# A change to a kernel

A Trainium2 kernel in Tile for eight cores. Each change is traced through the code before it is run; then its result is given, and at the end why.

## The inputs

From the reference program:

~~~python
kernel_name = 'mk_xattn_seq_d1_seqx_r4_1e631f'
~~~

The reference program's inputs, by name, type and shape, before any split over the cores:

~~~text
x: bfloat16 [32, 256, 256]
ctx_768: bfloat16 [32, 256, 192]
L0_xattn_ln1_g: bfloat16 [256]
L0_xattn_ln1_b: bfloat16 [256]
L0_xattn_ln2_g: bfloat16 [256]
L0_xattn_ln2_b: bfloat16 [256]
L0_xattn_ln3_g: bfloat16 [256]
L0_xattn_ln3_b: bfloat16 [256]
L0_xattn_sa_wq: bfloat16 [256, 1024]
L0_xattn_sa_wk: bfloat16 [256, 1024]
L0_xattn_sa_wv: bfloat16 [256, 1024]
L0_xattn_sa_wo: bfloat16 [1024, 256]
L0_xattn_sa_bo: bfloat16 [256]
L0_xattn_ca_wq: bfloat16 [256, 1024]
L0_xattn_ca_wk: bfloat16 [192, 1024]
L0_xattn_ca_wv: bfloat16 [192, 1024]
L0_xattn_ca_wo: bfloat16 [1024, 256]
L0_xattn_ca_bo: bfloat16 [256]
L0_xattn_ff_w1: bfloat16 [256, 2048]
L0_xattn_ff_b1: bfloat16 [2048]
L0_xattn_ff_w2: bfloat16 [1024, 256]
L0_xattn_ff_b2: bfloat16 [256]
~~~

## The kernel

This version passes the check below.

~~~python
import concourse.bass as bass
import concourse.tile as tile
from concourse import mybir
from concourse.masks import make_identity
BF = mybir.dt.bfloat16
F32 = mybir.dt.float32
ACTF = mybir.ActivationFunctionType
OP = mybir.AluOpType
AX = mybir.AxisListType
NB = 4
P = 128
GROUPS = [list(range(8))]
def input_shard_spec():
    s = (("core_a", "core_b", "hbm"), None, None)
    return {"x": s, "ctx_768": s}
def kernel(tc, ins, outs):
    nc = tc.nc
    I = {k.replace("L0_xattn_", ""): v for k, v in ins.items()}
    out = outs[0]
    V, A, T, G = nc.vector, nc.scalar, nc.tensor, nc.gpsimd
    out_v = out[:, :, :].rearrange("(r b) (p i) d -> b p r (i d)", b=NB, i=2)
    from contextlib import ExitStack
    with ExitStack() as es:
        const = es.enter_context(tc.sbuf_pool(name="const", bufs=1))
        work = es.enter_context(tc.sbuf_pool(name="work", bufs=2))
        ptp = es.enter_context(tc.sbuf_pool(name="ptp", bufs=4))
        ps_s = es.enter_context(tc.psum_pool(name="ps_s", bufs=2))
        ps_o = es.enter_context(tc.psum_pool(name="ps_o", bufs=2))
        ps_m = es.enter_context(tc.psum_pool(name="ps_m", bufs=2))
        xin = [const.tile([P, 2, 256], BF, name=f"xin{b}") for b in range(NB)]
        cin = [const.tile([P, 2, 192], BF, name=f"cin{b}") for b in range(NB)]
        def load_x(b):
            nc.sync.dma_start(out=xin[b][:], in_=I["x"][b].rearrange("(p i) d -> p i d", i=2))
        def load_c(b):
            nc.sync.dma_start(out=cin[b][:], in_=I["ctx_768"][b].rearrange("(p i) d -> p i d", i=2))
        def wload(name, kp, eng):
            w = I[name]
            K, N = w.shape
            t = const.tile([kp, K // kp, N], BF, name="w_" + name)
            eng.dma_start(out=t[:], in_=w[:, :].rearrange("(k p) n -> p k n", p=kp))
            return t
        load_x(0)
        vec = const.tile([28, P], BF, name="vec")
        for n, nm in enumerate(["ln1_g", "ln1_b", "ln2_g", "ln2_b", "ln3_g", "ln3_b"]):
            A.dma_start(out=vec[2 * n : 2 * n + 2, :], in_=I[nm][:].rearrange("(k p) -> k p", p=P))
        A.dma_start(out=vec[12:28, :], in_=I["ff_b1"][:].rearrange("(k p) -> k p", p=P))
        wq = wload("sa_wq", P, nc.sync)
        wk = wload("sa_wk", P, A)
        wv = wload("sa_wv", P, nc.sync)
        load_c(0)
        load_x(1)
        bob = {}
        for nm in ("sa_bo", "ca_bo", "ff_b2"):
            t = const.tile([P, 256], BF, name="b_" + nm)
            nc.sync.dma_start(out=t[:], in_=I[nm][:].partition_broadcast(P))
            bob[nm] = t
        wo = wload("sa_wo", P, nc.sync)
        cwk = wload("ca_wk", 96, A)
        cwv = wload("ca_wv", 96, nc.sync)
        cwq = wload("ca_wq", P, A)
        cwo = wload("ca_wo", P, nc.sync)
        w1 = wload("ff_w1", P, A)
        w2 = wload("ff_w2", P, nc.sync)
        for b in range(1, NB):
            load_c(b)
            if b > 1:
                load_x(b)
        ident = const.tile([P, P], BF, name="ident")
        make_identity(nc, ident[:])
        cols = const.tile([P, 28], F32, name="cols")
        pv = ps_m.tile([P, 28], BF, name="pm")
        T.transpose(pv[:], vec[:], ident[:28, :28])
        V.tensor_copy(cols[:], pv[:])
        mhalf = const.tile([P, 2], F32, name="mhalf")
        G.memset(mhalf[:], -0.5)
        vaug = {}
        for w in ("s", "c"):
            for n in range(2):
                t = const.tile([P, 2, 16, 65], BF, name=f"vaug{w}{n}")
                G.memset(t[:, :, :, 64:65], 1.0)
                vaug[w, n] = t
        rz = const.tile([P, 2, NB, 2, 16], F32, name="rz")
        def layernorm_T(x, gi, tag):
            st = work.tile([P, 2, 6], F32, name="st")
            mv = work.tile([P, 2, 2], F32, name="mv")
            for i in range(2):
                V.bn_stats(st[:, i, :], x[:, i, :])
                V.bn_aggr(mv[:, i, :], st[:, i, :])
            rs = work.tile([P, 2], F32, name="rs")
            G.tensor_scalar_add(rs[:], mv[:, :, 1], 1e-5)
            G.tensor_tensor(rs[:], rs[:], mhalf[:], op=OP.pow)
            xn = work.tile([P, 2, 256], BF, name="xn")
            for i in range(2):
                V.tensor_scalar(xn[:, i, :], x[:, i, :], mv[:, i, 0:1], rs[:, i : i + 1], op0=OP.subtract, op1=OP.mult)
            pt = ps_m.tile([P, 2, 256], BF, name="pm")
            for k in range(2):
                for i in range(2):
                    T.transpose(pt[:, k, i * P : (i + 1) * P], xn[:, i, k * P : (k + 1) * P], ident[:])
            hT = work.tile([P, 2, 256], BF, name="hT" + tag)
            for k in range(2):
                V.tensor_scalar(hT[:, k, :], pt[:, k, :], cols[:, gi + k : gi + k + 1], cols[:, gi + 2 + k : gi + 3 + k], op0=OP.mult, op1=OP.add)
            return hT
        def proj_T(w, hT, name, kp, evac):
            t = work.tile([P, 8, 256], BF, name=name)
            for m2 in range(4):
                ps = ps_m.tile([P, 2, 256], F32, name="pm")
                for j in range(2):
                    m = 2 * m2 + j
                    for k in range(2):
                        T.matmul(ps[:, j, :], lhsT=w[:, k, m * P : (m + 1) * P], rhs=hT[:kp, k, :], start=k == 0, stop=k == 1)
                evac(t[:, 2 * m2 : 2 * m2 + 2, :], ps[:])
            return t
        def proj_V(w, hT, t, kp, evac):
            for i in range(2):
                for n in range(2):
                    ps = ps_m.tile([P, 8, 64], F32, name="pm")
                    for k in range(2):
                        T.matmul(ps[:].rearrange("p a b -> p (a b)"), lhsT=hT[:kp, k, i * P : (i + 1) * P], rhs=w[:, k, n * 512 : (n + 1) * 512], start=k == 0, stop=k == 1)
                    evac(t[:, i, n * 8 : (n + 1) * 8, 0:64], ps[:])
        def dve(o, i):
            V.tensor_copy(o, i)
        def act(o, i):
            A.copy(o, i)
        def attention(a, b, qT, kT, va):
            osb = work.tile([P, 2, 1024], BF, name="osb")
            oT = work.tile([P, 8, 256], BF, name="oT")
            for g in range(4):
                po = [ps_o.tile([P, 4, 65], F32, name="po") for _ in range(2)]
                for mm in range(2):
                    m = 2 * g + mm
                    ps = ps_s.tile([P, 2, 2, 256], F32, name="ps")
                    for jt in range(2):
                        for h in range(2):
                            T.matmul(ps[:, h, jt, :], lhsT=kT[h * 64 : h * 64 + 64, m, jt * P : (jt + 1) * P], rhs=qT[h * 64 : h * 64 + 64, m, :], start=True, stop=True)
                    pT = ptp.tile([P, 2, 2, 256], BF, name="pT")
                    A.activation(pT[:], ps[:], ACTF.Exp, scale=0.125)
                    for i in range(2):
                        for h in range(2):
                            for jt in range(2):
                                T.matmul(po[i][:, 2 * mm + h, :], lhsT=pT[:, h, jt, i * P : (i + 1) * P], rhs=va[:, jt, 2 * m + h, :], start=jt == 0, stop=jt == 1)
                for i in range(2):
                    r = rz[:, a, b, i, 4 * g : 4 * g + 4]
                    V.reciprocal(r, po[i][:, :, 64])
                    V.tensor_tensor(osb[:, i, g * 256 : (g + 1) * 256].rearrange("p (h d) -> p h d", d=64), po[i][:, :, 0:64], r.unsqueeze(2).to_broadcast([P, 4, 64]), op=OP.mult)
                if g % 2 == 1:
                    hf = g // 2
                    pt = ps_m.tile([P, 4, 256], BF, name="pm")
                    for m4 in range(4):
                        for i in range(2):
                            T.transpose(pt[:, m4, i * P : (i + 1) * P], osb[:, i, (hf * 4 + m4) * P : (hf * 4 + m4 + 1) * P], ident[:])
                    V.tensor_copy(oT[:, hf * 4 : hf * 4 + 4, :], pt[:])
            return oT
        def out_proj(aT, w, res, name, dt):
            ps = ps_m.tile([P, 2, 256], F32, name="pm")
            for i in range(2):
                for m in range(8):
                    T.matmul(ps[:, i, :], lhsT=aT[:, m, i * P : (i + 1) * P], rhs=w[:, m, :], start=m == 0, stop=m == 7)
            y = work.tile([P, 2, 256], dt, name=name)
            V.tensor_tensor(y[:], ps[:], res[:], op=OP.add)
            return y
        def add_bias(x, bias, name, dt):
            t = work.tile([P, 2, 256], dt, name=name)
            for i in range(2):
                G.tensor_tensor(t[:, i, :], x[:, i, :], bias[:], op=OP.add)
            return t
        every = [const.tile([P, 8, 512], BF, name=f"every{b}") for b in range(NB)]
        for b in range(NB):
            x0 = xin[b]
            hT = layernorm_T(x0, 0, "1")
            xb = add_bias(x0, bob["sa_bo"], "xb0", F32)
            qT = proj_T(wq, hT, "qT", P, dve)
            kT = proj_T(wk, hT, "kT", P, act)
            va = vaug["s", b % 2]
            proj_V(wv, hT, va, P, act)
            oT = attention(0, b, qT, kT, va)
            x1 = out_proj(oT, wo, xb, "x1", F32)
            ptc = ps_m.tile([96, 2, 256], BF, name="pm")
            for k in range(2):
                for i in range(2):
                    T.transpose(ptc[:, k, i * P : (i + 1) * P], cin[b][:, i, k * 96 : (k + 1) * 96], ident[:])
            cT = work.tile([96, 2, 256], BF, name="cT")
            V.tensor_copy(cT[:], ptc[:])
            ckT = proj_T(cwk, cT, "ckT", 96, act)
            cva = vaug["c", b % 2]
            proj_V(cwv, cT, cva, 96, act)
            hT = layernorm_T(x1, 4, "2")
            xb = add_bias(x1, bob["ca_bo"], "xb1", F32)
            cqT = proj_T(cwq, hT, "cqT", P, dve)
            oT = attention(1, b, cqT, ckT, cva)
            x2 = out_proj(oT, cwo, xb, "x2", F32)
            hT = layernorm_T(x2, 8, "3")
            xb = add_bias(x2, bob["ff_b2"], "xb2", F32)
            gT = work.tile([P, 8, 256], BF, name="gT")
            for m in range(8):
                pg = ps_m.tile([P, 2, 256], F32, name="pm")
                for j, mm in enumerate((m + 8, m)):
                    for k in range(2):
                        T.matmul(pg[:, j, :], lhsT=w1[:, k, mm * P : (mm + 1) * P], rhs=hT[:, k, :], start=k == 0, stop=k == 1)
                ge = ptp.tile([P, 256], BF, name="ge")
                A.activation(ge[:], pg[:, 0, :], ACTF.Gelu, bias=cols[:, 12 + 8 + m : 13 + 8 + m])
                V.scalar_tensor_tensor(gT[:, m, :], pg[:, 1, :], cols[:, 12 + m : 13 + m], ge[:], op0=OP.add, op1=OP.mult)
            y = out_proj(gT, w2, xb, "y", BF)
            with tc.collective(replica_groups=GROUPS, shared_outs=[every[b][:]], sems=1) as cc:
                (recv,) = cc.sems
                inc = cc.remote_dma_broadcast_einops(every[b][:], y[:].rearrange("p i d -> p (i d)"), remote_sem=recv, repeat="R p f -> S p R f")
                cc.wait_inc(recv, inc, acquire=[every[b][:]])
            nc.sync.dma_start(out=out_v[b], in_=every[b][:])
~~~

## The check

Each version is built for the chip and then run in the instruction-level simulator with its race detector on. The run must end, and the outputs must be finite and agree with the reference within bounds. A version can fail by a data race, a semaphore race, a deadlock, NaN or inf, wrong values, a read of memory that it has not written, or a refusal by the build. The simulator fills memory that was never written with NaN and refuses most reads of bytes that still belong to an earlier tile. Tile gives a tile its slot at its first write; tiles of one tag take their slots in the order in which the code first writes them, while other ready work may be reordered; a deadlock over slots is found when the kernel is built.

## Change 1, to the kernel above

~~~diff
--- before.py
+++ after.py
@@ -6,7 +6,7 @@
 F32 = mybir.dt.float32
 ACTF = mybir.ActivationFunctionType
 OP = mybir.AluOpType
-AX = mybir.AxisListType
+ET = mybir.EngineType
 NB = 4
 P = 128
 GROUPS = [list(range(8))]
@@ -24,184 +24,299 @@
         const = es.enter_context(tc.sbuf_pool(name="const", bufs=1))
         work = es.enter_context(tc.sbuf_pool(name="work", bufs=2))
         ptp = es.enter_context(tc.sbuf_pool(name="ptp", bufs=4))
+        keep = es.enter_context(tc.sbuf_pool(name="keep", bufs=NB))
         ps_s = es.enter_context(tc.psum_pool(name="ps_s", bufs=2))
         ps_o = es.enter_context(tc.psum_pool(name="ps_o", bufs=2))
         ps_m = es.enter_context(tc.psum_pool(name="ps_m", bufs=2))
-        xin = [const.tile([P, 2, 256], BF, name=f"xin{b}") for b in range(NB)]
-        cin = [const.tile([P, 2, 192], BF, name=f"cin{b}") for b in range(NB)]
-        def load_x(b):
-            nc.sync.dma_start(out=xin[b][:], in_=I["x"][b].rearrange("(p i) d -> p i d", i=2))
-        def load_c(b):
-            nc.sync.dma_start(out=cin[b][:], in_=I["ctx_768"][b].rearrange("(p i) d -> p i d", i=2))
+        xin = const.tile([P, NB, 2, 256], BF, name="xin")
+        cin = const.tile([P, NB, 2, 192], BF, name="cin")
+        x_v = I["x"][:, :, :].rearrange("b (p i) d -> p b (i d)", i=2)
+        c_v = I["ctx_768"][:, :, :].rearrange("b (p i) d -> p b (i d)", i=2)
+        def load_x(a, z):
+            nc.sync.dma_start(out=xin[:, a:z].rearrange("p b i d -> p b (i d)"), in_=x_v[:, a:z])
         def wload(name, kp, eng):
             w = I[name]
             K, N = w.shape
             t = const.tile([kp, K // kp, N], BF, name="w_" + name)
             eng.dma_start(out=t[:], in_=w[:, :].rearrange("(k p) n -> p k n", p=kp))
             return t
-        load_x(0)
-        vec = const.tile([28, P], BF, name="vec")
-        for n, nm in enumerate(["ln1_g", "ln1_b", "ln2_g", "ln2_b", "ln3_g", "ln3_b"]):
-            A.dma_start(out=vec[2 * n : 2 * n + 2, :], in_=I[nm][:].rearrange("(k p) -> k p", p=P))
-        A.dma_start(out=vec[12:28, :], in_=I["ff_b1"][:].rearrange("(k p) -> k p", p=P))
+        vec1 = const.tile([4, P], BF, name="vec1")
+        vec2 = const.tile([24, P], BF, name="vec2")
+        def load_vec(dst, nm):
+            A.dma_start(out=dst, in_=I[nm][:].rearrange("(k p) -> k p", p=P))
+        load_x(0, 1)
+        load_vec(vec1[0:2, :], "ln1_g")
         wq = wload("sa_wq", P, nc.sync)
-        wk = wload("sa_wk", P, A)
+        load_vec(vec1[2:4, :], "ln1_b")
+        wk = wload("sa_wk", P, nc.sync)
         wv = wload("sa_wv", P, nc.sync)
-        load_c(0)
-        load_x(1)
+        load_x(1, 4)
+        nc.sync.dma_start(out=cin[:].rearrange("p b i d -> p b (i d)"), in_=c_v)
         bob = {}
-        for nm in ("sa_bo", "ca_bo", "ff_b2"):
+        def load_bias(nm):
             t = const.tile([P, 256], BF, name="b_" + nm)
-            nc.sync.dma_start(out=t[:], in_=I[nm][:].partition_broadcast(P))
+            A.dma_start(out=t[:], in_=I[nm][:].partition_broadcast(P))
             bob[nm] = t
+        load_bias("sa_bo")
+        cwk = wload("ca_wk", 96, nc.sync)
+        cwv = wload("ca_wv", 96, nc.sync)
         wo = wload("sa_wo", P, nc.sync)
-        cwk = wload("ca_wk", 96, A)
-        cwv = wload("ca_wv", 96, nc.sync)
-        cwq = wload("ca_wq", P, A)
+        load_vec(vec2[0:2, :], "ln2_g")
+        load_vec(vec2[2:4, :], "ln2_b")
+        cwq = wload("ca_wq", P, nc.sync)
+        load_bias("ca_bo")
         cwo = wload("ca_wo", P, nc.sync)
-        w1 = wload("ff_w1", P, A)
+        load_vec(vec2[4:6, :], "ln3_g")
+        load_vec(vec2[6:8, :], "ln3_b")
+        load_vec(vec2[8:24, :], "ff_b1")
+        load_bias("ff_b2")
+        w1 = wload("ff_w1", P, nc.sync)
         w2 = wload("ff_w2", P, nc.sync)
-        for b in range(1, NB):
-            load_c(b)
-            if b > 1:
-                load_x(b)
         ident = const.tile([P, P], BF, name="ident")
         make_identity(nc, ident[:])
-        cols = const.tile([P, 28], F32, name="cols")
-        pv = ps_m.tile([P, 28], BF, name="pm")
-        T.transpose(pv[:], vec[:], ident[:28, :28])
-        V.tensor_copy(cols[:], pv[:])
         mhalf = const.tile([P, 2], F32, name="mhalf")
         G.memset(mhalf[:], -0.5)
+        cols1 = const.tile([P, 4], F32, name="cols1")
+        cols2 = const.tile([P, 24], F32, name="cols2")
         vaug = {}
         for w in ("s", "c"):
             for n in range(2):
                 t = const.tile([P, 2, 16, 65], BF, name=f"vaug{w}{n}")
                 G.memset(t[:, :, :, 64:65], 1.0)
                 vaug[w, n] = t
-        rz = const.tile([P, 2, NB, 2, 16], F32, name="rz")
-        def layernorm_T(x, gi, tag):
+        rz = const.tile([P, 2, NB, 4, 2, 4], F32, name="rz")
+        every = [const.tile([P, 8, 512], BF, name=f"every{b}") for b in range(2)]
+        S = [dict() for _ in range(NB)]
+        def vec_cols(dst, src, n):
+            pv = ps_m.tile([P, 24], BF, name="pm")
+            T.transpose(pv[:, :n], src[:], ident[:n, :n])
+            V.tensor_copy(dst[:], pv[:, :n])
+        def ln_stats(x, name):
             st = work.tile([P, 2, 6], F32, name="st")
             mv = work.tile([P, 2, 2], F32, name="mv")
             for i in range(2):
                 V.bn_stats(st[:, i, :], x[:, i, :])
+            for i in range(2):
                 V.bn_aggr(mv[:, i, :], st[:, i, :])
             rs = work.tile([P, 2], F32, name="rs")
             G.tensor_scalar_add(rs[:], mv[:, :, 1], 1e-5)
             G.tensor_tensor(rs[:], rs[:], mhalf[:], op=OP.pow)
-            xn = work.tile([P, 2, 256], BF, name="xn")
+            xn = keep.tile([P, 2, 256], BF, name=name)
             for i in range(2):
                 V.tensor_scalar(xn[:, i, :], x[:, i, :], mv[:, i, 0:1], rs[:, i : i + 1], op0=OP.subtract, op1=OP.mult)
+            return xn
+        def ln_T(xn, c, gi, tag):
             pt = ps_m.tile([P, 2, 256], BF, name="pm")
             for k in range(2):
                 for i in range(2):
                     T.transpose(pt[:, k, i * P : (i + 1) * P], xn[:, i, k * P : (k + 1) * P], ident[:])
             hT = work.tile([P, 2, 256], BF, name="hT" + tag)
             for k in range(2):
-                V.tensor_scalar(hT[:, k, :], pt[:, k, :], cols[:, gi + k : gi + k + 1], cols[:, gi + 2 + k : gi + 3 + k], op0=OP.mult, op1=OP.add)
+                V.tensor_scalar(hT[:, k, :], pt[:, k, :], c[:, gi + k : gi + k + 1], c[:, gi + 2 + k : gi + 3 + k], op0=OP.mult, op1=OP.add)
             return hT
-        def proj_T(w, hT, name, kp, evac):
-            t = work.tile([P, 8, 256], BF, name=name)
-            for m2 in range(4):
+        def evac(eng, o, i):
+            if eng == "a":
+                A.copy(o, i)
+            else:
+                V.tensor_copy(o, i)
+        def add_bias(x, bias, name, nb):
+            t = keep.tile([P, 2, 256], F32, name=name, bufs=nb)
+            for i in range(2):
+                G.tensor_tensor(t[:, i, :], x[:, i, :], bias[:], op=OP.add)
+            return t
+        def c_projT(b, key, src, w, kp, c, eng):
+            def f():
+                hT = S[b][src]
                 ps = ps_m.tile([P, 2, 256], F32, name="pm")
                 for j in range(2):
-                    m = 2 * m2 + j
+                    m = 2 * c + j
                     for k in range(2):
                         T.matmul(ps[:, j, :], lhsT=w[:, k, m * P : (m + 1) * P], rhs=hT[:kp, k, :], start=k == 0, stop=k == 1)
-                evac(t[:, 2 * m2 : 2 * m2 + 2, :], ps[:])
-            return t
-        def proj_V(w, hT, t, kp, evac):
-            for i in range(2):
-                for n in range(2):
-                    ps = ps_m.tile([P, 8, 64], F32, name="pm")
-                    for k in range(2):
-                        T.matmul(ps[:].rearrange("p a b -> p (a b)"), lhsT=hT[:kp, k, i * P : (i + 1) * P], rhs=w[:, k, n * 512 : (n + 1) * 512], start=k == 0, stop=k == 1)
-                    evac(t[:, i, n * 8 : (n + 1) * 8, 0:64], ps[:])
-        def dve(o, i):
-            V.tensor_copy(o, i)
-        def act(o, i):
-            A.copy(o, i)
-        def attention(a, b, qT, kT, va):
-            osb = work.tile([P, 2, 1024], BF, name="osb")
-            oT = work.tile([P, 8, 256], BF, name="oT")
-            for g in range(4):
-                po = [ps_o.tile([P, 4, 65], F32, name="po") for _ in range(2)]
-                for mm in range(2):
-                    m = 2 * g + mm
-                    ps = ps_s.tile([P, 2, 2, 256], F32, name="ps")
-                    for jt in range(2):
-                        for h in range(2):
-                            T.matmul(ps[:, h, jt, :], lhsT=kT[h * 64 : h * 64 + 64, m, jt * P : (jt + 1) * P], rhs=qT[h * 64 : h * 64 + 64, m, :], start=True, stop=True)
-                    pT = ptp.tile([P, 2, 2, 256], BF, name="pT")
-                    A.activation(pT[:], ps[:], ACTF.Exp, scale=0.125)
+                t = work.tile([P, 2, 256], BF, name=f"{key}{c}")
+                evac(eng, t[:], ps[:])
+                S[b][key, c] = t
+            return (2, f)
+        def c_projV(b, a, src, w, kp, i, n, eng):
+            def f():
+                hT = S[b][src]
+                t = vaug[a, b % 2]
+                ps = ps_m.tile([P, 8, 64], F32, name="pm")
+                for k in range(2):
+                    T.matmul(ps[:].rearrange("p a b -> p (a b)"), lhsT=hT[:kp, k, i * P : (i + 1) * P], rhs=w[:, k, n * 512 : (n + 1) * 512], start=k == 0, stop=k == 1)
+                evac(eng, t[:, i, n * 8 : (n + 1) * 8, 0:64], ps[:])
+            return (2, f)
+        def c_ln1(b):
+            def f():
+                x = xin[:, b]
+                S[b]["xn1"] = ln_stats(x, "xn1")
+                S[b]["xb0"] = add_bias(x, bob["sa_bo"], "xb0", 4)
+            return (0, f)
+        def c_lnT(b, src, dst, c, gi):
+            def f():
+                S[b][dst] = ln_T(S[b][src], c, gi, dst)
+            return (1.2, f)
+        def c_ctxT(b):
+            def f():
+                ptc = ps_m.tile([96, 2, 256], BF, name="pm")
+                for k in range(2):
                     for i in range(2):
-                        for h in range(2):
-                            for jt in range(2):
-                                T.matmul(po[i][:, 2 * mm + h, :], lhsT=pT[:, h, jt, i * P : (i + 1) * P], rhs=va[:, jt, 2 * m + h, :], start=jt == 0, stop=jt == 1)
-                for i in range(2):
-                    r = rz[:, a, b, i, 4 * g : 4 * g + 4]
-                    V.reciprocal(r, po[i][:, :, 64])
-                    V.tensor_tensor(osb[:, i, g * 256 : (g + 1) * 256].rearrange("p (h d) -> p h d", d=64), po[i][:, :, 0:64], r.unsqueeze(2).to_broadcast([P, 4, 64]), op=OP.mult)
-                if g % 2 == 1:
-                    hf = g // 2
-                    pt = ps_m.tile([P, 4, 256], BF, name="pm")
-                    for m4 in range(4):
-                        for i in range(2):
-                            T.transpose(pt[:, m4, i * P : (i + 1) * P], osb[:, i, (hf * 4 + m4) * P : (hf * 4 + m4 + 1) * P], ident[:])
-                    V.tensor_copy(oT[:, hf * 4 : hf * 4 + 4, :], pt[:])
-            return oT
-        def out_proj(aT, w, res, name, dt):
+                        T.transpose(ptc[:, k, i * P : (i + 1) * P], cin[:, b, i, k * 96 : (k + 1) * 96], ident[:])
+                cT = work.tile([96, 2, 256], BF, name="cT")
+                V.tensor_copy(cT[:], ptc[:])
+                S[b]["cT"] = cT
+            return (1.2, f)
+        def c_oT(a, b, g):
+            def f():
+                osb = S[b]["osb", a, g]
+                pt = ps_m.tile([P, 2, 256], BF, name="pm")
+                for m in range(2):
+                    for i in range(2):
+                        T.transpose(pt[:, m, i * P : (i + 1) * P], osb[:, i, m * P : (m + 1) * P], ident[:])
+                t = work.tile([P, 2, 256], BF, name=f"oT{g}")
+                V.tensor_copy(t[:], pt[:])
+                S[b]["oT", a, g] = t
+            return (1.0, f)
+        def mm_out(b, lhs, w, res, name, dt):
             ps = ps_m.tile([P, 2, 256], F32, name="pm")
             for i in range(2):
                 for m in range(8):
-                    T.matmul(ps[:, i, :], lhsT=aT[:, m, i * P : (i + 1) * P], rhs=w[:, m, :], start=m == 0, stop=m == 7)
+                    T.matmul(ps[:, i, :], lhsT=lhs(m)[:, i * P : (i + 1) * P], rhs=w[:, m, :], start=m == 0, stop=m == 7)
             y = work.tile([P, 2, 256], dt, name=name)
-            V.tensor_tensor(y[:], ps[:], res[:], op=OP.add)
+            V.tensor_tensor(y[:], ps[:], S[b][res][:], op=OP.add)
             return y
-        def add_bias(x, bias, name, dt):
-            t = work.tile([P, 2, 256], dt, name=name)
-            for i in range(2):
-                G.tensor_tensor(t[:, i, :], x[:, i, :], bias[:], op=OP.add)
-            return t
-        every = [const.tile([P, 8, 512], BF, name=f"every{b}") for b in range(NB)]
-        for b in range(NB):
-            x0 = xin[b]
-            hT = layernorm_T(x0, 0, "1")
-            xb = add_bias(x0, bob["sa_bo"], "xb0", F32)
-            qT = proj_T(wq, hT, "qT", P, dve)
-            kT = proj_T(wk, hT, "kT", P, act)
-            va = vaug["s", b % 2]
-            proj_V(wv, hT, va, P, act)
-            oT = attention(0, b, qT, kT, va)
-            x1 = out_proj(oT, wo, xb, "x1", F32)
-            ptc = ps_m.tile([96, 2, 256], BF, name="pm")
-            for k in range(2):
-                for i in range(2):
-                    T.transpose(ptc[:, k, i * P : (i + 1) * P], cin[b][:, i, k * 96 : (k + 1) * 96], ident[:])
-            cT = work.tile([96, 2, 256], BF, name="cT")
-            V.tensor_copy(cT[:], ptc[:])
-            ckT = proj_T(cwk, cT, "ckT", 96, act)
-            cva = vaug["c", b % 2]
-            proj_V(cwv, cT, cva, 96, act)
-            hT = layernorm_T(x1, 4, "2")
-            xb = add_bias(x1, bob["ca_bo"], "xb1", F32)
-            cqT = proj_T(cwq, hT, "cqT", P, dve)
-            oT = attention(1, b, cqT, ckT, cva)
-            x2 = out_proj(oT, cwo, xb, "x2", F32)
-            hT = layernorm_T(x2, 8, "3")
-            xb = add_bias(x2, bob["ff_b2"], "xb2", F32)
-            gT = work.tile([P, 8, 256], BF, name="gT")
-            for m in range(8):
+        def c_oproj(a, b):
+            def f():
+                w, bias, res, xo, xbn = ((wo, "ca_bo", "xb0", "xn2", "xb1"), (cwo, "ff_b2", "xb1", "xn3", "xb2"))[a]
+                x1 = mm_out(b, lambda m: S[b]["oT", a, m // 2][:, m % 2, :], w, res, f"x{a + 1}", F32)
+                S[b][xo] = ln_stats(x1, xo)
+                S[b][xbn] = add_bias(x1, bob[bias], xbn, 2 + a)
+            return (8, f)
+        def c_ff1(b, m):
+            def f():
+                if m == 0:
+                    S[b]["gT"] = [work.tile([P, 256], BF, name=f"gT{q}") for q in range(8)]
+                hT = S[b]["hT3"]
                 pg = ps_m.tile([P, 2, 256], F32, name="pm")
                 for j, mm in enumerate((m + 8, m)):
                     for k in range(2):
                         T.matmul(pg[:, j, :], lhsT=w1[:, k, mm * P : (mm + 1) * P], rhs=hT[:, k, :], start=k == 0, stop=k == 1)
                 ge = ptp.tile([P, 256], BF, name="ge")
-                A.activation(ge[:], pg[:, 0, :], ACTF.Gelu, bias=cols[:, 12 + 8 + m : 13 + 8 + m])
-                V.scalar_tensor_tensor(gT[:, m, :], pg[:, 1, :], cols[:, 12 + m : 13 + m], ge[:], op0=OP.add, op1=OP.mult)
-            y = out_proj(gT, w2, xb, "y", BF)
-            with tc.collective(replica_groups=GROUPS, shared_outs=[every[b][:]], sems=1) as cc:
-                (recv,) = cc.sems
-                inc = cc.remote_dma_broadcast_einops(every[b][:], y[:].rearrange("p i d -> p (i d)"), remote_sem=recv, repeat="R p f -> S p R f")
-                cc.wait_inc(recv, inc, acquire=[every[b][:]])
-            nc.sync.dma_start(out=out_v[b], in_=every[b][:])
+                A.activation(ge[:], pg[:, 0, :], ACTF.Gelu, bias=cols2[:, 8 + 8 + m : 9 + 8 + m])
+                V.scalar_tensor_tensor(S[b]["gT"][m][:], pg[:, 1, :], cols2[:, 8 + m : 9 + m], ge[:], op0=OP.add, op1=OP.mult)
+            return (2, f)
+        def c_ff2(b):
+            def f():
+                y = mm_out(b, lambda m: S[b]["gT"][m], w2, "xb2", "y", BF)
+                with tc.collective(replica_groups=GROUPS, shared_outs=[every[b % 2][:]], sems=1) as cc:
+                    (recv,) = cc.sems
+                    inc = cc.remote_dma_broadcast_einops(every[b % 2][:], y[:].rearrange("p i d -> p (i d)"), remote_sem=recv, repeat="R p f -> S p R f")
+                    cc.wait_inc(recv, inc, acquire=[every[b % 2][:]])
+                nc.sync.dma_start(out=out_v[b], in_=every[b % 2][:])
+            return (8, f)
+        def scores(a, b, g):
+            q, k = (("q", "k"), ("cq", "ck"))[a]
+            qT, kT = S[b][q, g], S[b][k, g]
+            pTs = []
+            pss = []
+            for mm in range(2):
+                ps = ps_s.tile([P, 2, 2, 256], F32, name="ps")
+                for jt in range(2):
+                    for h in range(2):
+                        T.matmul(ps[:, h, jt, :], lhsT=kT[h * 64 : h * 64 + 64, mm, jt * P : (jt + 1) * P], rhs=qT[h * 64 : h * 64 + 64, mm, :], start=True, stop=True)
+                pss.append(ps)
+            for mm in range(2):
+                pT = ptp.tile([P, 2, 2, 256], BF, name="pT")
+                A.activation(pT[:], pss[mm][:], ACTF.Exp, scale=0.125)
+                pTs.append(pT)
+            return pTs
+        def av(a, b, g, pTs):
+            va = vaug["sc"[a], b % 2]
+            osb = work.tile([P, 2, 256], BF, name="osb")
+            for i in range(2):
+                po = ps_o.tile([P, 4, 65], F32, name="po")
+                for mm in range(2):
+                    for h in range(2):
+                        for jt in range(2):
+                            T.matmul(po[:, 2 * mm + h, :], lhsT=pTs[mm][:, h, jt, i * P : (i + 1) * P], rhs=va[:, jt, 4 * g + 2 * mm + h, :], start=jt == 0, stop=jt == 1)
+                r = rz[:, a, b, g, i, :]
+                V.reciprocal(r, po[:, :, 64])
+                V.tensor_tensor(osb[:, i, :].rearrange("p (h d) -> p h d", d=64), po[:, :, 0:64], r.unsqueeze(2).to_broadcast([P, 4, 64]), op=OP.mult)
+            S[b]["osb", a, g] = osb
+        def qk(b, c):
+            return [c_projT(b, "q", "hT1", wq, P, c, "v"), c_projT(b, "k", "hT1", wk, P, c, "a")]
+        def vv(b, n):
+            return [c_projV(b, "s", "hT1", wv, P, i, n, "a") for i in range(2)]
+        def ckv(b):
+            r = [c_ctxT(b)]
+            for c in range(4):
+                r.append(c_projT(b, "ck", "cT", cwk, 96, c, "av"[c % 2]))
+            for n in range(2):
+                r += [c_projV(b, "c", "cT", cwv, 96, i, n, "a") for i in range(2)]
+            return r
+        def cq(b, c0, c1):
+            r = [c_projT(b, "cq", "hT2", cwq, P, c, "av"[c % 2]) for c in range(c0, c1)]
+            return ([c_lnT(b, "xn2", "hT2", cols2, 0)] if c0 == 0 else []) + r
+        def qkv(b):
+            return [c_lnT(b, "xn1", "hT1", cols1, 0)] + qk(b, 0) + qk(b, 1) + vv(b, 0) + vv(b, 1) + qk(b, 2) + qk(b, 3)
+        def ff1(b):
+            return [c_lnT(b, "xn3", "hT3", cols2, 4)] + [c_ff1(b, m) for m in range(8)]
+        def run(l):
+            for _, f in l:
+                f()
+        phases = [(0, 0), (0, 1), (1, 0), (0, 2), (1, 1), (0, 3), (1, 2), (1, 3)]
+        fills = [
+            vv(0, 0) + qk(0, 1) + vv(0, 1) + [c_ln1(1)] + qk(0, 2) + qk(0, 3) + qkv(1)[:9] + [c_ln1(2)],
+            [c_oproj(0, 0)] + qkv(1)[9:] + ckv(0) + cq(0, 0, 4),
+            [c_oproj(0, 1)] + qkv(2) + [c_ln1(3)],
+            [c_oproj(1, 0)] + ckv(1) + cq(1, 0, 4),
+            [c_oproj(0, 2)] + qkv(3) + ckv(2)[:5],
+            [c_oproj(1, 1)] + ckv(2)[5:] + cq(2, 0, 4) + ckv(3)[:5],
+            [c_oproj(0, 3)] + ckv(3)[5:] + cq(3, 0, 4) + [c_lnT(0, "xn3", "hT3", cols2, 4), c_lnT(1, "xn3", "hT3x", cols2, 4)],
+            [c_oproj(1, 2), c_ff2(0), c_ff2(1)],
+        ]
+        with tc.manual_schedule(engines={ET.PE, ET.Activation}):
+            vec_cols(cols1, vec1, 4)
+            c_ln1(0)[1]()
+            run([c_lnT(0, "xn1", "hT1", cols1, 0)])
+            run(qk(0, 0))
+            pend = None
+            first2 = True
+            for pi, (a, b) in enumerate(phases):
+                fill = list(fills[pi])
+                for g in range(4):
+                    pT = scores(a, b, g)
+                    if pend is not None:
+                        pa, pb, pg, ppT = pend
+                        av(pa, pb, pg, ppT)
+                        t = c_oT(pa, pb, pg)
+                        pos = 0
+                        if g == 0:
+                            fill.insert(0, t)
+                        else:
+                            fill.insert(min(1, len(fill)), t)
+                        if pi == 7 and g == 0:
+                            fill.pop(0)
+                            S[1]["hT3"] = S[1].get("hT3x")
+                            run([c_ff1(0, m) for m in range(4)])
+                            t[1]()
+                            run([c_ff1(0, m) for m in range(4, 8)] + [c_ff1(1, m) for m in range(8)])
+                    pend = (a, b, g, pT)
+                    if first2:
+                        first2 = False
+                        vec_cols(cols2, vec2, 24)
+                    budget = sum(c for c, _ in fill) / (4 - g)
+                    done = 0
+                    while fill and (g == 3 or done < budget - 0.5):
+                        c, f = fill.pop(0)
+                        f()
+                        done += c
+            pa, pb, pg, ppT = pend
+            av(pa, pb, pg, ppT)
+            run([c_lnT(2, "xn3", "hT3", cols2, 4)])
+            run([c_oT(pa, pb, pg)])
+            run([c_oproj(1, 3)])
+            run([c_ff1(2, m) for m in range(8)])
+            run([c_lnT(3, "xn3", "hT3", cols2, 4)])
+            run([c_ff2(2)])
+            run([c_ff1(3, m) for m in range(8)])
+            run([c_ff2(3)])
~~~

### Trace

1. The diff in order.
 - `AX` goes and `ET` comes. Pool `keep` (bufs=4) is added.
 - `xin` and `cin` become one tile each, loaded by `load_x(0, 1)`, `load_x(1, 4)` and one `c_v` DMA.
 - `vec`/`cols` split into `vec1`/`cols1` (4 rows) and `vec2`/`cols2` (24 rows). Loads change order and queue.
 - `rz` is `[P, 2, NB, 4, 2, 4]`; `every` shrinks from four tiles to two.
 - Projections are chunked into tags `q0..3`, `k0..3`, `cq0..3`, `ck0..3`; `osb` and `oT{g}` are per g; `gT0..7` are separate.
 - `xn*` and `xb*` move to `keep`. Attention splits into `scores` and a delayed `av`.
 - A phase list with fills runs under `manual_schedule` on PE and Activation.

2. Columns. `vec1` rows 0-1 are ln1_g and 2-3 ln1_b. `ln_T(..., cols1, 0)` reads `gi+k` and `gi+2+k`, so 0..3. `vec2` holds ln2 at 0-3, ln3_g at 4-5, ln3_b at 6-7 and ff_b1 at 8-23. Calls use gi=0 and gi=4; ff1 reads 8+m (last 15) and 16+m (last 23). `vec_cols(cols2, ...)` runs after the first `scores`, before any reader. All rows have a writer.

3. Heads. `scores` takes tile g, slot mm, i.e. m=2g+mm. `av` reads head `4 * g + 2 * mm + h`, which is 2m+h. `osb` holds 256 columns per g, and `c_oT` transposes two 128-column pieces. `mm_out` takes `m // 2`, `m % 2` against `w[:, m, :]`. For m=7 that is oT3 piece 1, channels 896..1023. The indices agree.

4. Is every chunk produced before its first use? Phase 0 costs total 37.2.
 - g=0: budget 9.3, runs while done < 8.8: v, v, q1, k1, v (10).
 - g=1: `av(0,0,0)` reads heads 0-3, written by both `vv(0,0)` parts. Budget 28.2/3=9.4: v, oT0, ln1(1), q2, k2, q3.
 - g=2: q2/k2 exist. Budget 10.1: k3, oT1, lnT(1), q0, k0, q1.
 - g=3: q3/k3 exist. `av(0,0,2)` reads heads 8-11, whose second `vv(0,1)` part ran at g=1. The rest drains.
 - Phase 1, total 43.4: g=0 runs oT3, oproj(0,0), q2; g=1 runs k2, oT, q3, k3, ctxT, ck0, ck1. Scores 2 and 3 have their inputs.
 - Later phases get q/k or cq/ck wholly from earlier phases, which drain at g=3.
 Nothing is read before it is produced.

5. Does `c_oproj` ever precede the oT3 it needs? At g=0 `fill.insert(0, t)` puts oT3 first and oproj second. The smallest budget in phases 1-6 is phase 6, 28.6/4=7.15, and 1 < 6.65 still lets oproj follow. In phase 7 g=0, `fill.pop(0)` removes exactly t, and `t[1]()` is called before oproj(1,2). The order holds.

6. Slots under fixed PE/ACT order: can a third tile of a two-slot tag come before the first one's last reader?
 - q/k: b=2 is written in phase 2, b=0 read in phase 0; b=3 in phase 4, b=1 read in phase 1.
 - ck: b=2 in phase 4 after b=0's reads in phase 2; b=3 in phase 5 after b=1's in phase 4. cq: b=3 in phase 6, b=1 read in phase 4.
 - cT: b=3 in phase 5, b=1 finished in phase 3.
 - `oT{g}`: its reader comes at the next g=0, or after the loop for the last phase.
 - `pT`, four slots: scores(g+1) needs the pair of g-1, read by `av(g-1)`, issued between scores(g) and scores(g+1).
 - gT: b=0 and 1 fill both slots in phase 7, ff2(0) and ff2(1) read them there, b=2 comes after. b=3 follows ff2(2).
 No cycle appears.

7. `osb` has two slots, and phase 7 delays transposes. g=0 runs oproj (8 ≥ 5.5). g=1: `[ff2(0), t0, ff2(1)]`, budget 5.67, only ff2(0) runs, so t0 waits. g=2: `av(1,3,1)` writes the second slot, then t0, t1, ff2(1) run. g=3: `av` writes a third osb after t0. Two live at most, so this closes.

8. `keep`. xb1 has 2 slots: b=0 lives phases 1-3, b=1 phases 2-5, b=2 from phase 4, b=3 from phase 6; each start follows a release. xb2 has 3: b=0 from phase 3, b=1 from 5, b=2 in 7, b=3 after ff2(0) read b=0. xb0 and xn* have four tiles in four slots.

9. `vaug` reuse. `vv(2)` rewrites s0 in phase 2; the last reader `av(0,0,3)` is traced in phase 1. `vv(3)` rewrites s1 in phase 4 after `av(0,1,3)` in phase 2. c0 is rewritten in phase 5, its reader was in phase 3 g=0; c1 in phase 6, its reader in phase 5 g=0. Column 64 is never rewritten. Program order gives the right values, and tracked dependencies order the engines.

10. PSUM. ps_s is 4 KiB by 2, four banks; ps_o two; ps_m two: eight. `scores` keeps bank h for row tile h, so the two row tiles never access the same bank at the same time, which the Trainium skill's PSUM page says software must ensure. Starts in po clear bits, not finished data, as that page states. `pm` tiles are held one at a time.

11. `every[b % 2]`: does a peer's broadcast for b=2 overwrite `every[0]` while this core's out DMA for b=0 still reads it? Local tracking orders this core's collective after its DMA. A peer's write needs a handshake: the collective declares `shared_outs=[every[b % 2][:]]`, and a collective sends ready signals that its peers wait for. Such a signal for a shared output depends on earlier accesses of that tile, here the out DMA. The handshake's body is not printed, so some risk remains. `recv` comes per collective; each wait is for its own inc.

12. SBUF bytes per partition: const about 88,900; work about 72,000; ptp 10,240; keep 12,288+18,432=30,720. The sum is near 201,900 against about 208 KiB, over 10 KiB free.

13. `hT3x` is a separate tag; `S[1]["hT3"]` is set before ff1(1). The b=2 and b=3 uses of `hT3` follow ff1(0). Pool touches only SBUF (`mv`, `rs`, `x`, `bias` and others), and PSUM is read by DVE and ACT. The AP merges `(i d)` are contiguous on both sides.

14. Nothing traced leads to a failure. The riskiest new access is the remote write into `every[0]` at b=2, closed by `shared_outs` with its ready signals. Next is slot pressure under the manual order, closed by the counts in steps 6-8. The forecast is a pass.

Verdict before the run: it passes the check (chance of passing: 80 in 100).

### Result

The version passed the check.

## Why change 1 passed

A near version deadlocked:

~~~text
concourse.bass_interp.DeadlockException: Deadlock detected!
Tile xn_2126 (needed by I-2127, InstTensorScalarPtr from kernel.py::105) is waiting for a slot of tag 'xn' (without tag= or offset=, a tile's tag is its name) of pool 'work' (bufs=2); all of that tag's slots are held by xn_1207, xn_1829.
If the tiles on a line above must be live at the same time, raise bufs= for their tag or give some of them another tag.
Core 0, ins I-2237, InstMatmult from kernel.py::111 deadlocked waiting for instruction I-2127, InstTensorScalarPtr from kernel.py::105 to complete in instruction I-2237
[cut]
~~~

From that version to this one (the hunks that bear on the fault; 4 others are left out):

~~~diff
--- before.py
+++ after.py
@@ -25,4 +25,5 @@
         work = es.enter_context(tc.sbuf_pool(name="work", bufs=2))
         ptp = es.enter_context(tc.sbuf_pool(name="ptp", bufs=4))
+        keep = es.enter_context(tc.sbuf_pool(name="keep", bufs=NB))
         ps_s = es.enter_context(tc.psum_pool(name="ps_s", bufs=2))
         ps_o = es.enter_context(tc.psum_pool(name="ps_o", bufs=2))
@@ -101,5 +102,5 @@
             G.tensor_scalar_add(rs[:], mv[:, :, 1], 1e-5)
             G.tensor_tensor(rs[:], rs[:], mhalf[:], op=OP.pow)
-            xn = work.tile([P, 2, 256], BF, name="xn")
+            xn = keep.tile([P, 2, 256], BF, name=name)
             for i in range(2):
                 V.tensor_scalar(xn[:, i, :], x[:, i, :], mv[:, i, 0:1], rs[:, i : i + 1], op0=OP.subtract, op1=OP.mult)
@@ -148,6 +149,6 @@
             def f():
                 x = xin[:, b]
-                S[b]["xn1"] = ln_stats(x)
-                S[b]["xb0"] = add_bias(x, bob["sa_bo"], "xb0")
+                S[b]["xn1"] = ln_stats(x, "xn1")
+                S[b]["xb0"] = add_bias(x, bob["sa_bo"], "xb0", 4)
             return (0, f)
         def c_lnT(b, src, dst, c, gi):
@@ -188,6 +189,6 @@
                 w, bias, res, xo, xbn = ((wo, "ca_bo", "xb0", "xn2", "xb1"), (cwo, "ff_b2", "xb1", "xn3", "xb2"))[a]
                 x1 = mm_out(b, lambda m: S[b]["oT", a, m // 2][:, m % 2, :], w, res, f"x{a + 1}", F32)
-                S[b][xo] = ln_stats(x1)
-                S[b][xbn] = add_bias(x1, bob[bias], xbn)
+                S[b][xo] = ln_stats(x1, xo)
+                S[b][xbn] = add_bias(x1, bob[bias], xbn, 2 + a)
             return (8, f)
         def c_ff1(b, m):
~~~

The weakest place was the life of the normalised tiles. `c_ln1(2)` ends the fill of phase 0 and its `c_lnT` comes in phase 2; `c_ln1(3)` ends the fill of phase 2 and its `c_lnT` comes in phase 4, while `c_oproj` makes `xn2` and `xn3` tiles of other batches in between. PE and Activation keep the written order under `tc.manual_schedule(engines={ET.PE, ET.Activation})`, so PE cannot skip ahead to free a slot.

The near version wrote `xn = work.tile([P, 2, 256], BF, name="xn")`: one tag, two slots. Its message says `xn_2126` waits while `xn_1207` and `xn_1829` hold both slots, and matmult I-2237 waits for the write I-2127. Likely the holders are two early layernorm results whose transposes stand later on PE; the message does not name their batches.

Here `xn = keep.tile([P, 2, 256], BF, name=name)` in a pool with `bufs=NB` gives `xn1`, `xn2` and `xn3` four slots each, one per batch, so no write of these tiles ever waits for a slot. `xb0` also has four. `xb1` has two and `xb2` three, and each later write follows, in the PE order, the `mm_out` that frees a slot. The rule comes from the message: tiles of one tag live together must not outnumber its slots when the reader that would free one is queued behind the waiter.

On a chip. No chip run of this version is shown, and a pass in the simulator leaves that open.

The trace in hindsight. The forecast was right. Step 8 decided it: "xb0 and xn* have four tiles in four slots" is the difference from the deadlocked version, though the step gives it one clause.

Step 6 recounts correctly. Batch 0's cross attention is phase 2 and `ck` for b=2 is made in phase 4; batch 1's is phase 4 and `ck` for b=3 is made in phase 5. The phase totals 37.2, 43.4 and 28.6 recount as well.

Step 11 rested on the collective's unprinted body, as it says; the pass settles that doubt for the simulator only. Step 12's pool totals were approximate.

To carry over. When a change fixes the PE order and computes a stage's inputs several phases early, count per tag how many tiles are live at once against its slots, and check that the reader freeing a slot stands before the instruction that needs the new tile.
